# A change to a kernel

A Trainium2 kernel in raw Bass. Each change is traced through the code before it is run; then its result is given, and at the end why.

## The inputs

The reference program's inputs, by name, type and shape:

~~~text
x: float32 [32, 128, 512]
fside_16xSxS_0: float32 [16, 128, 128]
cond_64: float32 [32, 64]
mask_BxS_bk0: bool [32, 128]
mask_BxS_bf1: bool [32, 128]
L0_cond_g_in: float32 [512]
L0_cond_null_attn_bias: float32 [16]
L0_cond_Wq: float32 [512, 1024]
L0_cond_Wkv: float32 [512, 128]
L0_cond_Wo: float32 [1024, 512]
L0_cond_g_out: float32 [512]
L1_cond_g_norm: float32 [512]
L1_cond_Wq: float32 [512, 1024]
L1_cond_Wkv: float32 [512, 128]
L1_cond_q_scale: float32 [64]
L1_cond_k_scale: float32 [64]
L1_cond_null_attn_bias: float32 [16]
L1_cond_w0: float32 [1, 512]
L1_cond_b0: float32 [512]
L1_cond_g0: float32 [512]
L1_cond_w1: float32 [512, 512]
L1_cond_b1: float32 [512]
L1_cond_g1: float32 [512]
L1_cond_w2: float32 [512, 16]
L1_cond_b2: float32 [16]
L1_cond_Wout: float32 [1024, 512]
L1_cond_g_out: float32 [512]
~~~

## The kernel

This version passes the check below. Parts that the changes do not touch are left out, as marked.

~~~python
from contextlib import ExitStack
import concourse.bass as bass
from concourse import mybir
ALU = mybir.AluOpType
ACT = mybir.ActivationFunctionType
AX = mybir.AxisListType
F32 = mybir.dt.float32
F32R = mybir.dt.float32r
I32 = mybir.dt.int32
U8 = mybir.dt.uint8
P = 128
B = 32
D = 512
H = 16
DH = 64
INNER = H * DH
LAYERS = 2
N = LAYERS * B
KC = D // P
OC = INNER // P
QKV = INNER + 2 * DH
HALF = P // 2
LOW = P + 2
UP = HALF + 2
LOWS = 2 * LOW
GW = 2 * LOW + 2 * UP
PW = 2 * P + 2 * HALF
G = 4
HG = H // G
PARTS = [(0, 6), (6, 6), (12, 4)]
EPS = 1e-5
TINY = 1e-24
BIG = 1e38
FIRST, LAST = 3, B - 4
def low_blocks(t):
    return t[:, 0:LOWS].rearrange("p (e j) -> p e j", e=2)
def up_blocks(t):
    return t[:, LOWS:GW].rearrange("p (e j) -> p e j", e=2)
def block_columns(k):
    return (k * LOW, (k + 1) * LOW) if k < 2 else (LOWS + (k - 2) * UP, LOWS + (k - 1) * UP)
def part_columns(p):
    first, count = PARTS[p]
    return first * DH, QKV if p == len(PARTS) - 1 else (first + count) * DH
def count(m, d=0):
    layer, b = m
    return b + (layer * B + 1 + d)
def wait(e, sem, m, d=0, by=1):
    value = count(m, d) * by
    if not (isinstance(value, int) and value <= 0):
        e.wait_ge(sem, value)
def wait_in_layer1(e, sem, m, d=0):
    value = m[1] + (1 + d)
    if not (isinstance(value, int) and value <= 0):
        e.wait_ge(sem, value)
def step_count(at):
    return count(at(3)) if at(3) is not None else count(at(-1), 4)
def is_item(m, layer, b):
    return isinstance(m[1], int) and m == (layer, b)
def opens_layer(m):
    return is_item(m, m[0], 0)
def stream(e, step, between=None):
    def straight(first, last):
        for n in range(first, last):
            if between:
                between(n)
            step(lambda d, n=n: ((n + d) // B, (n + d) % B) if 0 <= n + d < N else None)
    straight(-3, FIRST)
    for layer in range(LAYERS):
        with e.Fori(FIRST, LAST + 1) as i:
            step(lambda d: (layer, i + d))
        straight(layer * B + LAST + 1, (layer + 1) * B + FIRST if layer + 1 < LAYERS else N + 1)
def build(nc, x, bias0, cond, mask0, mask1, g_in, null_bias, wq, wkv, wo, g_out, q_scale, k_scale,
          w0, b0, g0, w1, b1, g1, w2, b2, out):
    x_mid = nc.dram_tensor("x_mid", (B, P, D), F32, kind="Internal").ap()
    table = nc.dram_tensor("bias_table", (H, P, 2 * P), F32, kind="Internal").ap()
    x_of = [x, x_mid]
    out_of = [x_mid, out]
    with ExitStack() as ctx:
        def sb(name, shape, dt=F32):
            return ctx.enter_context(nc.sbuf_tensor(name, shape, dt))
        def psum(name):
            return ctx.enter_context(nc.psum_tensor(name, [P, 512], F32))
        def sem(name):
            return ctx.enter_context(nc.semaphore(name))
        def sems(name, n):
            return [sem(f"{name}{i}") for i in range(n)]
        wq_h = sb("wq_h", [P, KC, QKV], F32R)
        wq_l = sb("wq_l", [P, KC, QKV], F32R)
# ... lines 89 to 91 left out
        wo_raw = sb("wo_raw", [P, OC, D])
        bias = sb("bias", [P, LAYERS, G, GW])
        causal = sb("causal", [P, P])
        causal_low = sb("causal_low", [P, P])
        causal_up = sb("causal_up", [P, HALF])
        mask = sb("mask", [P, LAYERS, B, P], U8)
        g_in_sb = sb("g_in_sb", [P, LAYERS, KC])
        g_out_sb = sb("g_out_sb", [P, LAYERS, D])
        null_bias_sb = sb("null_bias_sb", [P, LAYERS, H])
        null_k = sb("null_k", [P, DH])
        null_k_col = sb("null_k_col", [P, 1])
        qs_col = sb("qs_col", [P, 1])
        ks_col = sb("ks_col", [P, 1])
        null_kn = sb("null_kn", [P, LAYERS])
        null_v = sb("null_v", [P, DH])
        null_v_col = sb("null_v_col", [P, 1])
# ... lines 108 to 124 left out
        var_eps = sb("var_eps", [P, 2])
# ... lines 126 to 184 left out
        net_step = sem("net_step")
# ... lines 186 to 191 left out
        var_eps_done = sem("var_eps_done")
        rstd_done = sem("rstd_done")
# ... lines 194 to 229 left out
        WQ_LOADS = [1, 1, 2]
        SMALL_LOADS = 12 + 2 * LAYERS
        BIAS_LOADS = 8
        ROW_LOADS = 2 * LAYERS
        NET_LOADS = 8
# ... lines 235 to 239 left out
        def _(e):
            def load_wq(layer):
                for p, (first, n) in enumerate(PARTS):
                    cols = slice(first * DH, (first + n) * DH)
                    e.dma_start(wq_raw[:, :, cols], wq[layer][:, cols].rearrange("(c p) n -> p c n", p=P))\
                        .then_inc(wq_loaded[p], 16)
                e.dma_start(wq_raw[:, :, INNER:QKV], wkv[layer].rearrange("(c p) n -> p c n", p=P))\
                    .then_inc(wq_loaded[2], 16)
            def load_wo(layer):
                e.dma_start(wo_raw[:, :, :], wo[layer].rearrange("(c p) n -> p c n", p=P)).then_inc(wo_loaded, 16)
            def row(v):
                return v.rearrange("(a n) -> a n", a=1)
            def small(dst, src, **how):
                e.dma_start(dst, src, **how).then_inc(small_loaded, 16)
# ... lines 254 to 266 left out
            def low_and_up(layer, pair):
                rows = slice(pair * HALF, (pair + 1) * HALF)
                groups = bias[rows, layer, :, :]
                low = groups[:, :, 0:LOWS].rearrange("p g (e j) -> p g e j", e=2)[:, :, :, 2:LOW]
                up = groups[:, :, LOWS:GW].rearrange("p g (e j) -> p g e j", e=2)[:, :, :, 2:UP]
                return low, up
            def load_bias0():
                heads = bias0.rearrange("(g r e) i j -> r i g e j", g=G, r=2)
                for pair in range(2):
                    low, up = low_and_up(0, pair)
                    for k in range(2):
                        e.dma_start(low[:, :, k, :], heads[pair, HALF:P, :, k, :]).then_inc(bias0_loaded, 16)
                        e.dma_start(up[:, :, k, :], heads[pair, 0:HALF, :, k, 0:HALF]).then_inc(bias0_loaded, 16)
            def load_bias1():
                line, head = 2 * P - 1, 2 * P * P
                for pair in range(2):
                    low, up = low_and_up(1, pair)
                    for dst, first, keys in ((low, HALF, P), (up, 0, HALF)):
                        for k in range(2):
                            shifted = bass.AP(table.tensor, (2 * pair + k) * head + first * line + P - 1,
                                              [[line, HALF], [HG * head, G], [1, keys]])
                            e.dma_start(dst[:, :, k, :], shifted).then_inc(bias1_loaded, 16)
            def step(at):
                if (m := at(-1)) is not None:
                    if is_item(m, 0, 0):
                        e.wait_ge(net_step, TABLE)
                    wait(e, x_out_ready, m, -1)
                    e.dma_start(x_res[:, :], x_of[m[0]][m[1]]).then_inc(res_loaded, 16)
                if (m := at(3)) is not None:
                    wait(e, xn_ready, m, -1)
                    if m[0] == 1:
                        e.wait_ge(x_stored, (m[1] + 1) * 16)
                    e.dma_start(x_in[:, :], x_of[m[0]][m[1]]).then_inc(x_loaded, 16)
                if (m := at(-1)) is not None:
                    wait(e, x_out_ready, m)
                    e.dma_start(out_of[m[0]][m[1]], x_out).then_inc(x_stored, 16)
            def between(n):
                if n == -2:
                    load_wq(0)
                if n == -1:
                    load_wo(0)
                    load_bias0()
                    for layer in range(LAYERS):
                        e.dma_start(g_out_sb[:, layer, :], row(g_out[layer]).broadcast_to([P, D])).then_inc(rows_loaded, 16)
                        m = (mask0, mask1)[layer].rearrange("(a b) s -> a b s", a=1)
# ... lines 312 to 327 left out
        def _(e):
# ... lines 329 to 336 left out
            def net_deviation(ve):
                e.wait_ge(net_step, ve)
                e.tensor_tensor(rstd[:, 0:1], var_eps[:, 0:1], minus_half[:, 0:1], ALU.pow).then_inc(net_step, 1)
            net_deviation(VE1)
            def blocks_of(layer, rows):
                groups = bias[rows, layer, :, :]
                return [groups[:, :, 0:LOWS].rearrange("p g (e j) -> p g e j", e=2),
                        groups[:, :, LOWS:GW].rearrange("p g (e j) -> p g e j", e=2)]
            def causal_masks():
# ... lines 346 to 360 left out
            def place_nulls():
                e.memset(mask_row[:, 0:2], 0.0)
                e.wait_ge(small_loaded, 16 * SMALL_LOADS)
                placed = 0
                for layer in range(LAYERS):
                    for blocks in blocks_of(layer, slice(0, P)):
                        last = e.memset(blocks[:, :, :, 1], -BIG)
                last.then_inc(nulls_placed, 1)
                for layer in range(LAYERS):
                    for pair in range(2):
                        rows = slice(pair * HALF, (pair + 1) * HALF)
                        of_pair = null_bias_sb[rows, layer, :].rearrange("p (g r e) -> p r g e", g=G, r=2)
                        for blocks in blocks_of(layer, rows):
# ... lines 374 to 377 left out
            def mask_bias0():
                e.wait_ge(bias0_loaded, 16 * BIAS_LOADS)
                e.wait_ge(causal_ready, 4)
                low, up = blocks_of(0, slice(0, P))
                for blocks, seen, keys in ((low, causal_low, P), (up, causal_up, HALF)):
                    keyed = blocks[:, :, :, 2:2 + keys]
                    for g in range(G):
                        last = e.tensor_tensor(keyed[:, g, :, :], keyed[:, g, :, :],
                                               seen[:, :].unsqueeze(1).broadcast_to([P, 2, keys]), ALU.add)
                last.then_inc(causal_ready, 1)
            def between(n):
                if n == -2:
                    causal_masks()
                    place_nulls()
                if n == -1:
                    for c in range(OC):
                        e.wait_ge(wo_h_ready, c + 1)
                        last = e.tensor_tensor(wo_l[:, c, :], wo_raw[:, c, :], wo_h[:, c, :].bitcast(F32), ALU.subtract)
                    last.then_inc(wo_ready, 2)
                    net_deviation(VE2)
                    mask_bias0()
            def masked_bias(m, g):
                if opens_layer(m):
                    if m[0] == 0:
                        e.wait_ge(causal_ready, 5)
                    else:
                        e.wait_ge(bias1_loaded, 16 * BIAS_LOADS)
                if g < 2:
                    wait(e, mask_ready, m)
                wait(e, s_ready[(g + 2) % G], m, -1 if g < 2 else 0)
                to, of = bias_g[:, g % 2, :], bias[:, m[0], g, :]
                e.tensor_tensor(low_blocks(to), low_blocks(of),
                                mask_row[:, :].unsqueeze(1).broadcast_to([P, 2, LOW]), ALU.add)
                e.tensor_tensor(up_blocks(to), up_blocks(of),
                                mask_row[:, 0:UP].unsqueeze(1).broadcast_to([P, 2, UP]), ALU.add)\
                    .then_inc(bias_ready[g], 1)
            def normalise(m, g):
                wait(e, rden_ready[g], m)
                wait(e, pt_psum[(g + 2) % G], m, -1 if g < 2 else 0)
                of, to, r = p_raw[:, g % 2, :], p_sb[:, g % 2, :], rden[:, HG * g:HG * (g + 1)].unsqueeze(2)
                e.tensor_tensor(to[:, 0:2 * P].rearrange("p (e j) -> p e j", e=2), low_blocks(of)[:, :, 2:LOW],
                                r[:, 0:2, :].broadcast_to([P, 2, P]), ALU.mult)
                e.tensor_tensor(to[:, 2 * P:PW].rearrange("p (e j) -> p e j", e=2), up_blocks(of)[:, :, 2:UP],
                                r[:, 2:4, :].broadcast_to([P, 2, HALF]), ALU.mult).then_inc(p_ready[g], 1)
            def norms(m, p):
                if m[0] == 0:
                    return
                first, n = PARTS[p]
                n += p == 2
                wait_in_layer1(e, q_sum[p], m)
                e.nop(nofuse=True)
                e.tensor_scalar(ssc[:, first:first + n], ss[:, first:first + n], TINY, None, ALU.max)\
                    .then_inc(q_clamp[p], 1)
                wait_in_layer1(e, q_clamp[p], m)
                e.tensor_tensor(rnorm[:, first:first + n], ssc[:, first:first + n], minus_half[:, 0:n], ALU.pow)\
                    .then_inc(q_norm[p], 1)
            def inverse_deviations(at):
                e.wait_ge(var_eps_done, step_count(at))
                e.tensor_tensor(rstd[:, :], var_eps[:, :], minus_half[:, 0:2], ALU.pow).then_inc(rstd_done, 1)
            def step(at):
                def on(d, stage, *which):
                    if at(d) is not None:
                        stage(at(d), *which)
                on(0, masked_bias, 2)
                on(0, normalise, 0)
                on(1, norms, 0)
                on(0, masked_bias, 3)
                on(1, norms, 1)
                on(0, normalise, 1)
                on(1, norms, 2)
                on(0, normalise, 2)
                on(1, masked_bias, 0)
                on(0, normalise, 3)
                on(1, masked_bias, 1)
                inverse_deviations(at)
            stream(e, step, between)
        @block.scalar
        def _(e):
            def net_load(dst, src):
                e.dma_start(dst, src).then_inc(net_loaded, 16)
            def row(v):
                return v.rearrange("(a n) -> a n", a=1).broadcast_to([P, D])
            net_load(w0_b, w0.broadcast_to([P, D]))
            net_load(b0_b, row(b0))
            net_load(g_b[0], row(g0))
            net_load(g_b[1], row(g1))
            net_load(b1_b, row(b1))
            net_load(w1_sb[:, :, :], w1.rearrange("(c p) n -> p c n", p=P))
            net_load(w2_sb[:, :, :], w2.rearrange("(c p) n -> p c n", p=P))
            net_load(b2_col[:, :], b2.rearrange("(h a) -> h a", a=1))
            def net_silu(gain, exp):
                e.wait_ge(net_step, gain)
                e.activation(net_e, net, ACT.Exp, scale=-1.0).then_inc(net_step, 1)
            def net_copy(tp, copy):
                e.wait_ge(net_step, tp)
                e.activation(net_t, bank_t[:, :].rearrange("p (c t) -> p c t", c=KC), ACT.Copy).then_inc(net_step, 1)
            def project_weights(layer, p):
                first, n = PARTS[p]
                lo, hi = first * DH, QKV if p == 2 else (first + n) * DH
                e.wait_ge(wq_loaded[p], 16 * WQ_LOADS[p] * (layer + 1))
                e.wait_ge(small_loaded, 16 * SMALL_LOADS)
                if layer:
                    e.wait_ge(q_psum[p], B)
                for c in range(KC):
                    e.activation(wq_h[:, c, lo:hi], wq_raw[:, c, lo:hi], ACT.Copy, scale=g_in_sb[:, layer, c:c + 1])\
                        .then_inc(wq_h_ready[p], 1)
                if p == 2 and layer == 0:
                    output_weights(0, 0)
                    output_weights(0, 1)
            def output_weights(layer, half):
                e.wait_ge(wo_loaded, 16 * (layer + 1))
                if layer:
                    e.wait_ge(wo_half[half], B)
                for c in range(4 * half, 4 * half + 4):
                    e.activation(wo_h[:, c, :], wo_raw[:, c, :], ACT.Copy).then_inc(wo_h_ready, 1)
            def split_xt(m):
                wait(e, xt_psum, m)
                wait(e, q_psum[2], m, -1)
                e.activation(xt_h[:, :, :], bank_t[:, :].rearrange("p (c t) -> p c t", c=KC), ACT.Copy)\
                    .then_inc(xt_h_ready, 1)
            def q_out(m, p):
                first, n = PARTS[p]
                wait(e, q_psum[p], m)
                if m[0] == 0:
                    wait(e, qt_psum[1], m, -1)
                    e.activation(q_nat[:, first * DH:(first + n) * DH], bank_q[p % 2][:, 0:n * DH], ACT.Copy)\
                        .then_inc(q_done[p] if p < 2 else q_copied, 1)
                else:
                    n += p == 2
                    wait_in_layer1(e, q_sum[(p + 2) % 3], m, 0 if p else -1)
                    e.activation(squares[:, 0:n * DH], bank_q[p % 2][:, 0:n * DH], ACT.Square)\
                        .then_inc(squares_ready[p], 1)
            def split_qt(m, half):
                wait(e, qt_psum[half], m)
                wait(e, s_psum[2 * half + 1], m, -1)
                e.activation(qt_h[:, 2 * half:2 * half + 2, :, :],
                             bank_t[:, :].rearrange("p (g u t) -> p g u t", g=2, u=2),
                             ACT.Copy).then_inc(qt_h_ready[half], 1)
            def split_kt(m):
                wait(e, kt_psum, m)
                wait(e, s_psum[3], m, -1)
                for half in range(2):
                    r = slice(half * DH, (half + 1) * DH)
                    last = e.activation(kt_h[r, half, 2:LOW], bank_t[r, 0:P], ACT.Copy)
                last.then_inc(kt_h_ready, 1)
            def split_v(m):
                wait(e, q_done[2], m)
                wait(e, pv_psum[1], m, -1)
                for half in range(2):
                    e.activation(v_h[:, half, half * DH:(half + 1) * DH], v_raw[:, :], ACT.Copy)
                for half in range(2):
                    r = slice(half * DH, (half + 1) * DH)
                    last = e.activation(v_h[r, 2, r], v_raw[0:HALF, :], ACT.Copy)
                last.then_inc(v_h_ready, 1)
            def exps(m, g):
                wait(e, neg_m_ready[g], m)
                wait(e, p_ready[(g + 2) % G], m, -1 if g < 2 else 0)
                for k in range(HG):
                    h = HG * g + k
                    lo, hi = block_columns(k)
                    last = e.activation(p_raw[:, g % 2, lo:hi], s_sb[:, g % 2, lo:hi], ACT.Exp,
                                        bias=neg_m[:, h:h + 1], accum_out=esum[:, h:h + 1])
                last.then_inc(exp_ready[g], 1)
            def split_pt(m, g):
                wait(e, pt_psum[g], m)
                wait(e, pv_psum[g // 2], m, -1)
                e.activation(pt_h[:, g, :], bank_p[:, 0:PW], ACT.Copy).then_inc(pt_h_ready[g], 1)
            def split_ot(m, half):
                wait(e, pv_psum[half], m)
                wait(e, wo_half[half], m, -1)
                e.activation(ot_h[:, 4 * half:4 * half + 4, :], bank_o[:, :].rearrange("p (c t) -> p c t", c=4),
                             ACT.Identity, bias=null_v_col[:, :]).then_inc(ot_h_ready[half], 1)
            def step(at):
                def on(d, stage, *which):
                    if at(d) is not None:
                        stage(at(d), *which)
                on(1, split_xt)
                on(1, start_weights)
                on(0, exps, 0)
                on(1, q_out, 0)
                on(1, next_weights, 0)
                on(0, exps, 1)
                on(1, q_out, 1)
                on(1, next_weights, 1)
                on(0, exps, 2)
                on(0, split_v)
                on(0, split_pt, 0)
                on(-1, split_ot, 1)
                on(1, q_out, 2)
                on(1, next_weights, 2)
                on(0, start_copy)
                on(1, split_qt, 0)
                on(1, start_exp)
                on(0, exps, 3)
                on(0, split_pt, 1)
                on(-1, next_output, 0)
                on(1, split_qt, 1)
                on(0, split_pt, 2)
                on(1, split_kt)
                on(0, split_ot, 0)
                on(0, split_pt, 3)
                on(-1, next_output, 1)
            def start_weights(m):
                if is_item(m, 0, 0):
                    project_weights(0, 2)
            def start_exp(m):
                if is_item(m, 0, 0):
                    net_silu(GAIN2, EXP2)
            def start_copy(m):
                if is_item(m, 0, 0):
                    net_copy(TP2, TCOPY2)
            def next_output(m, half):
                if is_item(m, 0, B - 1):
                    output_weights(1, half)
            def next_weights(m, p):
                if is_item(m, 0, B - 1):
                    project_weights(1, p)
            net_silu(GAIN1, EXP1)
# ... lines 596 to 600 left out
        def _(e):
# ... lines 602 to 606 left out
            e.wait_ge(small_loaded, 16 * SMALL_LOADS)
            e.tensor_scalar(null_kn[:, 0:1], null_k_col[:, :], DH ** -0.5, None, ALU.mult)
            e.tensor_tensor(ks_col[:, :], ks_col[:, :], qs_col[:, :], ALU.mult)
            e.tensor_tensor(nk_sq[:, :], null_k[:, :], null_k[:, :], ALU.mult).then_inc(nk_step, 1)
# ... lines 611 to 616 left out
            e.wait_ge(nk_step, 3)
            e.tensor_scalar(nk_ss[:, 0:1], nk_ss[:, 1:2], TINY, None, ALU.max).then_inc(nk_step, 1)
            e.wait_ge(consts_ready, 4)
            e.wait_ge(nk_step, 5)
            e.tensor_tensor(null_kn[:, 1:2], ks_col[:, :], nk_ss[:, 1:2], ALU.mult).then_inc(nk_step, 1)
            e.wait_ge(nk_step, 6)
            def project_weights(layer, p):
                first, n = PARTS[p]
                lo, hi = first * DH, QKV if p == 2 else (first + n) * DH
                if layer:
                    e.wait_ge(q_psum[p], B)
                for c in range(KC):
                    e.wait_ge(wq_h_ready[p], KC * layer + c + 1)
                    last = e.scalar_tensor_tensor(out=wq_l[:, c, lo:hi], in0=wq_raw[:, c, lo:hi],
                                                  scalar=g_in_sb[:, layer, c:c + 1],
                                                  in1=wq_h[:, c, lo:hi].bitcast(F32),
                                                  op0=ALU.mult, op1=ALU.subtract)
                last.then_inc(wq_ready[p], 1)
            def output_weights(layer, half):
                for c in range(4 * half, 4 * half + 4):
                    e.wait_ge(wo_h_ready, OC * layer + c + 1)
                    last = e.tensor_tensor(wo_l[:, c, :], wo_raw[:, c, :], wo_h[:, c, :].bitcast(F32), ALU.subtract)
                last.then_inc(wo_ready, 1)
            def net_norm(pre, st, mv, ve, rstd_step, cen, gain, g):
                e.wait_ge(net_step, pre)
                e.bn_stats(moments[:, 0, :], net).then_inc(net_step, 1)
                e.wait_ge(net_step, st)
                e.bn_aggr(mean_var[:, 0, :], moments[:, 0, :]).then_inc(net_step, 1)
                e.wait_ge(net_step, mv)
                e.tensor_scalar(var_eps[:, 0:1], mean_var[:, 0, 1:2], EPS, None, ALU.add).then_inc(net_step, 1)
                e.wait_ge(net_step, rstd_step)
                e.tensor_scalar(net, net, mean_var[:, 0, 0:1], rstd[:, 0:1], ALU.subtract, ALU.mult)\
                    .then_inc(net_step, 1)
                e.wait_ge(net_step, cen)
                e.tensor_tensor(net, net, g, ALU.mult).then_inc(net_step, 1)
            def net_silu(exp, plus, rec, quarters=range(4)):
                if 0 in quarters:
                    e.wait_ge(net_step, exp)
                    e.tensor_scalar(net_e, net_e, 1.0, None, ALU.add).then_inc(net_step, 1)
                    e.wait_ge(net_step, plus)
                for k in quarters:
                    part = net_e[:, k * P:(k + 1) * P]
                    last = e.reciprocal(part, part)
                if 3 in quarters:
                    last.then_inc(net_step, 1)
                    e.wait_ge(net_step, rec)
                    e.tensor_tensor(net, net, net_e, ALU.mult).then_inc(net_step, 1)
            def net_first_layer():
                e.wait_ge(net_loaded, 16 * NET_LOADS)
                e.wait_ge(consts_ready, 4)
                e.tensor_copy(pos[:, :], pos_i[:, :]).then_inc(net_step, 1)
                e.wait_ge(net_step, POS)
                e.scalar_tensor_tensor(out=net, in0=w0_b, scalar=pos[:, :], in1=b0_b, op0=ALU.mult, op1=ALU.add)\
                    .then_inc(net_step, 1)
                net_norm(PRE1, ST1, MV1, VE1, RSTD1, CEN1, GAIN1, g_b[0])
                net_silu(EXP1, PLUS1, REC1)
            def net_second_layer():
                e.wait_ge(net_step, MM1)
                e.tensor_tensor(net, bank_y[:, :], b1_b, ALU.add).then_inc(net_step, 1)
                net_norm(PRE2, ST2, MV2, VE2, RSTD2, CEN2, GAIN2, g_b[1])
            def net_table():
                e.wait_ge(net_step, MM2)
                e.memset(table_sb[:, P:2 * P], -BIG)
                e.tensor_scalar(table_sb[:, 0:P], bank_y[0:H, 0:P], b2_col[:, :], None, ALU.add).then_inc(net_step, 1)
            def x_stats(m):
                wait(e, x_loaded, m, by=16)
                e.bn_stats(moments[:, 0, :], x_in[:, :]).then_inc(x_moments, 1)
            def y_stats(m):
                wait(e, wo_half[1], m)
                e.bn_stats(moments[:, 1, :], bank_y[:, :]).then_inc(y_moments, 1)
            def means_variances(at):
                last = None
                for i, (d, stats) in enumerate(((3, x_moments), (-1, y_moments))):
                    if at(d) is not None:
                        wait(e, stats, at(d))
                        e.nop(nofuse=True)
                        last = e.bn_aggr(mean_var[:, i, :], moments[:, i, :])
                last.then_inc(mean_var_done, 1)
                e.wait_ge(mean_var_done, step_count(at))
                e.tensor_scalar(var_eps[:, :], mean_var[:, :, 1], EPS, None, ALU.add).then_inc(var_eps_done, 1)
            def ln_apply(m):
                wait(e, rstd_done, m)
                wait(e, xt_psum, m, -1)
                e.tensor_scalar(xn[:, :], x_in[:, :], mean_var[:, 0, 0:1], rstd[:, 0:1], ALU.subtract, ALU.mult)\
                    .then_inc(xn_ready, 1)
            def split_xt(m):
                wait(e, xt_h_ready, m)
                e.tensor_tensor(xt_l[:, :, :], bank_t[:, :].rearrange("p (c t) -> p c t", c=KC),
                                xt_h[:, :, :].bitcast(F32), ALU.subtract).then_inc(xt_ready, 1)
            def q_sums(m, p):
                if m[0] == 0:
                    return
                first, n = PARTS[p]
                n += p == 2
                wait_in_layer1(e, squares_ready[p], m)
                e.reduce_sum(ss[:, first:first + n], squares[:, 0:n * DH].rearrange("p (h d) -> p h d", h=n), AX.X)\
                    .then_inc(q_sum[p], 1)
            def q_scale_out(m, p):
                first, n = PARTS[p]
                bank = bank_q[p % 2]
# ... lines 717 to 725 left out
                if p < 2:
                    return
                k0, v0 = n * DH, (n + 1) * DH
                k2 = bank[:, k0:v0].unsqueeze(1).broadcast_to([P, 2, DH])
                wait(e, kt_psum, m, -1)
                if m[0] == 0:
                    wait(e, q_copied, m)
                    e.tensor_scalar(k_nat[:, :, :], k2, DH ** -0.5, None, ALU.mult)
                else:
                    e.scalar_tensor_tensor(out=k_nat[:, :, :], in0=k2, scalar=rnorm[:, H:H + 1],
                                           in1=k_mul[:, :].unsqueeze(1).broadcast_to([P, 2, DH]),
# ... lines 737 to 739 left out
            def split_qt(m, half):
                wait(e, qt_h_ready[half], m)
                gs = slice(2 * half, 2 * half + 2)
                e.tensor_tensor(qt_l[:, gs, :, :], bank_t[:, :].rearrange("p (g u t) -> p g u t", g=2, u=2),
                                qt_h[:, gs, :, :].bitcast(F32), ALU.subtract).then_inc(qt_ready[half], 1)
            def split_kt(m):
                wait(e, kt_h_ready, m)
                for half in range(2):
                    r = slice(half * DH, (half + 1) * DH)
                    last = e.tensor_tensor(kt_l[r, half, 2:LOW], bank_t[r, 0:P], kt_h[r, half, 2:LOW].bitcast(F32),
                                           ALU.subtract)
                if opens_layer(m):
                    null_key(m[0])
                else:
                    last.then_inc(kt_ready, 1)
            def null_key(layer):
                for half in range(2):
                    r = slice(half * DH, (half + 1) * DH)
                    last = e.tensor_copy(kt_h[r, half, 0:1], null_kn[r, layer:layer + 1])
                last.then_inc(nk_step, 1)
                e.wait_ge(nk_step, 7 + layer)
                for half in range(2):
                    r = slice(half * DH, (half + 1) * DH)
                    last = e.tensor_tensor(kt_l[r, half, 0:1], null_kn[r, layer:layer + 1],
                                           kt_h[r, half, 0:1].bitcast(F32), ALU.subtract)
                last.then_inc(kt_ready, 1)
            def split_v(m):
                wait(e, v_h_ready, m)
                for half in range(2):
                    r = slice(half * DH, (half + 1) * DH)
                    e.tensor_tensor(v_l[:, half, r], v_raw[:, :], v_h[:, half, r].bitcast(F32), ALU.subtract)
                for half in range(2):
                    r = slice(half * DH, (half + 1) * DH)
                    last = e.tensor_tensor(v_l[r, 2, r], v_raw[0:HALF, :], v_h[0:HALF, 0, 0:DH].bitcast(F32),
                                           ALU.subtract)
                last.then_inc(v_ready, 1)
            def take_mask(m):
                if opens_layer(m):
                    e.wait_ge(rows_loaded, 16 * ROW_LOADS)
                wait(e, bias_ready[3], m, -1)
                e.tensor_scalar(mask_row[:, 2:LOW], mask[:, m[0], m[1], :], -1.0, BIG, ALU.add, ALU.mult)\
                    .then_inc(mask_ready, 1)
            def scores(m, g):
                hs = slice(HG * g, HG * (g + 1))
                wait(e, s_psum[g], m)
                wait(e, bias_ready[g], m)
                wait(e, exp_ready[(g + 2) % G], m, -1 if g < 2 else 0)
                e.tensor_tensor(s_sb[:, g % 2, :], bank_s[g % 2][:, 0:GW], bias_g[:, g % 2, :], ALU.add)\
                    .then_inc(s_ready[g], 1)
                wait(e, s_ready[g], m)
                e.reduce_max(neg_m[:, HG * g:HG * g + 2], low_blocks(s_sb[:, g % 2, :]), AX.X, negate=True)
                e.reduce_max(neg_m[:, HG * g + 2:HG * g + 4], up_blocks(s_sb[:, g % 2, :]), AX.X, negate=True)\
                    .then_inc(neg_m_ready[g], 1)
            def sums(m, g):
                hs = slice(HG * g, HG * (g + 1))
                wait(e, exp_ready[g], m)
                e.reciprocal(rden[:, hs], esum[:, hs]).then_inc(rden_ready[g], 1)
            def split_pt(m, g):
                wait(e, pt_h_ready[g], m)
                e.tensor_tensor(pt_l[:, g, :], bank_p[:, 0:PW], pt_h[:, g, :].bitcast(F32), ALU.subtract)\
                    .then_inc(pt_ready[g], 1)
            def split_ot(m, half):
                cs = slice(4 * half, 4 * half + 4)
                wait(e, ot_h_ready[half], m)
                e.scalar_tensor_tensor(out=ot_l[:, cs, :], in0=bank_o[:, :].rearrange("p (c t) -> p c t", c=4),
                                       scalar=null_v_col[:, :], in1=ot_h[:, cs, :].bitcast(F32),
                                       op0=ALU.add, op1=ALU.subtract).then_inc(ot_ready[half], 1)
            def y_center(m):
                wait(e, mean_var_done, m, 4)
                e.scalar_tensor_tensor(out=y_t, in0=bank_y[:, :], scalar=mean_var[:, 1, 0:1], in1=g_out_sb[:, m[0], :],
                                       op0=ALU.subtract, op1=ALU.mult).then_inc(y_out_of_psum, 1)
            def y_finish(m):
                wait(e, rstd_done, m, 4)
                wait(e, y_out_of_psum, m)
                wait(e, res_loaded, m, by=16)
                wait(e, x_stored, m, -1, by=16)
                e.scalar_tensor_tensor(out=x_out, in0=y_t, scalar=rstd[:, 1:2], in1=x_res[:, :],
                                       op0=ALU.mult, op1=ALU.add).then_inc(x_out_ready, 1)
            def step(at):
                def on(d, stage, *which):
                    if at(d) is not None:
                        stage(at(d), *which)
                on(1, split_xt)
                on(0, scores, 0)
                on(2, ln_apply)
                on(2, start_first_part)
                on(1, start_weights)
                on(0, scores, 1)
                on(0, sums, 0)
                on(1, q_sums, 0)
                on(0, scores, 2)
                on(0, sums, 1)
                on(1, q_scale_out, 0)
                on(1, next_weights, 0)
                on(1, q_sums, 1)
                on(0, scores, 3)
                on(1, q_scale_out, 1)
                on(1, next_weights, 1)
                on(0, split_v)
                on(1, q_sums, 2)
                on(0, split_pt, 0)
                on(0, sums, 2)
                on(-1, split_ot, 1)
                on(0, start_table)
                on(1, split_qt, 0)
                on(1, start_silu, [0])
                on(1, q_scale_out, 2)
                on(1, next_weights, 2)
                on(0, split_pt, 1)
                on(-1, next_output, 0)
                on(0, sums, 3)
                on(1, take_mask)
                on(3, x_stats)
                on(1, split_qt, 1)
                on(1, start_silu, [1])
                on(0, split_pt, 2)
                on(-1, y_stats)
                on(1, split_kt)
                on(1, start_silu, [2, 3])
                means_variances(at)
                on(0, split_ot, 0)
                on(-1, y_center)
                on(0, split_pt, 3)
                on(-1, next_output, 1)
                on(-1, y_finish)
            def start_first_part(m):
                if is_item(m, 0, 0):
                    project_weights(0, 0)
            def start_weights(m):
                if is_item(m, 0, 0):
                    project_weights(0, 2)
                    net_second_layer()
            def start_silu(m, quarters):
                if is_item(m, 0, 0):
                    net_silu(EXP2, PLUS2, REC2, quarters)
            def start_table(m):
                if is_item(m, 0, 0):
                    net_table()
            def next_output(m, half):
                if is_item(m, 0, B - 1):
                    output_weights(1, half)
            def next_weights(m, p):
                if is_item(m, 0, B - 1):
                    project_weights(1, p)
            def between(n):
                if n == -1:
                    project_weights(0, 1)
# ... lines 887 to 889 left out
        def _(e):
            e.wait_ge(consts_ready, 4)
            def product(out, passes):
                for k, (a, b) in enumerate(passes):
                    last = e.matmul(out, a, b, start=(k == 0), stop=(k == len(passes) - 1))
                return last
            def net_transposes(silu, tp):
                e.wait_ge(net_step, silu)
                for c in range(KC):
                    last = e.transpose(bank_t[:, c * P:(c + 1) * P], net[:, c * P:(c + 1) * P], ident[:, :])
                last.then_inc(net_step, 1)
            net_transposes(SILU1, TP1)
            def start_product(m):
                if is_item(m, 0, 0):
                    e.wait_ge(net_step, TCOPY1)
                    product(bank_y[:, :], [(net_t[:, c, :], w1_sb[:, c, :]) for c in range(KC)]).then_inc(net_step, 1)
            def start_table(m):
                if is_item(m, 0, 0):
                    wait(e, xt_ready, m, 1)
                    net_transposes(SILU2, TP2)
                    e.wait_ge(net_step, TCOPY2)
                    product(bank_y[0:H, 0:P], [(w2_sb[:, c, :], net_t[:, c, :]) for c in range(KC)])\
                        .then_inc(net_step, 1)
            def transpose_x(m):
                wait(e, xn_ready, m)
                if opens_layer(m) and m[0] == 0:
                    e.wait_ge(net_step, TCOPY1)
                else:
                    wait(e, kt_ready, m, -1)
                for c in range(KC):
                    last = e.transpose(bank_t[:, c * P:(c + 1) * P], xn[:, c * P:(c + 1) * P], ident[:, :])
                last.then_inc(xt_psum, 1)
            def project(m, p):
# ... lines 923 to 928 left out
                elif p == 1:
                    wait(e, q_done[1], m, -1)
                else:
                    wait(e, q_done[0], m)
                passes = []
# ... lines 934 to 937 left out
            def transpose_q(m, half):
                if half == 0:
                    wait(e, q_done[0], m)
                    wait(e, q_done[1], m)
                    wait(e, xt_ready, m)
                else:
                    wait(e, q_done[2], m)
                    wait(e, qt_ready[0], m)
# ... lines 946 to 950 left out
            def transpose_k(m):
                wait(e, qt_ready[1], m)
                e.transpose(bank_t[:, 0:P], k_nat[:, :, :].rearrange("p a d -> p (a d)"), ident[:, :])\
                    .then_inc(kt_psum, 1)
            def scores(m, g):
                if g % 2 == 0:
                    wait(e, qt_ready[g // 2], m)
                if g == 0:
                    wait(e, kt_ready, m)
                wait(e, s_ready[(g + 2) % G], m, -1 if g < 2 else 0)
                for u, cols, seen in ((1, slice(0, LOWS), LOW), (0, slice(LOWS, GW), UP)):
                    qh, ql = (t[:, g, u, :] for t in (qt_h, qt_l))
                    kh, kl = (t[:, :, 0:seen] for t in (kt_h, kt_l))
                    out = bank_s[g % 2][:, cols].rearrange("p (e j) -> p e j", e=2)
                    last = product(out, [(qh, kh), (qh, kl), (ql, kh)])
                last.then_inc(s_psum[g], 1)
            def transpose_p(m, g):
                wait(e, p_ready[g], m)
                wait(e, pt_ready[(g + 3) % G], m, -1 if g == 0 else 0)
                for k in range(PW // P):
                    cols = slice(k * P, (k + 1) * P)
                    last = e.transpose(bank_p[:, cols], p_sb[:, g % 2, cols], ident[:, :])
                last.then_inc(pt_psum[g], 1)
            def attend(m, half):
                wait(e, pt_ready[2 * half + 1], m)
                if half == 0:
                    wait(e, v_ready, m)
                wait(e, ot_ready[1 - half], m, -1 if half == 0 else 0)
                gs = slice(2 * half, 2 * half + 2)
                o = bank_o[:, :].rearrange("p (g r u i) -> p g r u i", g=2, r=2, u=2)
                def passes(k):
                    cols = slice(k * P, (k + 1) * P)
                    blocks = [t[:, gs, cols].rearrange("p g (r i) -> p g r i", r=2) for t in (pt_h, pt_l)]
                    vh, vl = (t[:, k, :] for t in (v_h, v_l))
                    return [(vh, blocks[0]), (vl, blocks[0]), (vh, blocks[1])]
                product(o[:, :, :, 0, :], passes(2))
                product(o[:, :, :, 1, :], passes(0) + passes(1)).then_inc(pv_psum[half], 1)
            def output(m, c0, c1):
                if opens_layer(m) and c0 % 4 == 0:
                    e.wait_ge(wo_ready, 2 * m[0] + c0 // 4 + 1)
                if is_item(m, 0, 0) and c0 == 0:
                    e.wait_ge(net_step, TABLE)
                if c0 == 0:
                    wait(e, y_out_of_psum, m, -1)
                if c0 % 4 == 0:
                    wait(e, ot_ready[c0 // 4], m)
                for c in range(c0, c1):
                    for k, (a, b) in enumerate(((ot_h, wo_h), (ot_h, wo_l), (ot_l, wo_h))):
                        last = e.matmul(bank_y[:, :], a[:, c, :], b[:, c, :], start=(c == 0 and k == 0),
                                        stop=(c == OC - 1 and k == 2))
                if c1 % 4 == 0:
                    last.then_inc(wo_half[c1 // 4 - 1], 1)
            def step(at):
                def on(d, stage, *which):
                    if at(d) is not None:
                        stage(at(d), *which)
                on(0, scores, 0)
                on(1, transpose_x)
                on(1, start_product)
                on(0, scores, 1)
                on(-1, attend, 1)
                on(-1, output, 0, 2)
                on(1, project, 0)
                on(0, scores, 2)
                on(1, project, 1)
                on(0, transpose_p, 0)
                on(0, scores, 3)
                on(1, project, 2)
                on(0, start_table)
                on(1, transpose_q, 0)
                on(-1, output, 2, 4)
                on(0, transpose_p, 1)
                on(-1, output, 4, 6)
                on(1, transpose_q, 1)
                on(0, transpose_p, 2)
                on(0, attend, 0)
                on(-1, output, 6, 8)
                on(1, transpose_k)
                on(0, transpose_p, 3)
            stream(e, step)
_INS = ["x", "fside_16xSxS_0", "cond_64", "mask_BxS_bk0", "mask_BxS_bf1",
        "L0_cond_g_in", "L0_cond_null_attn_bias", "L0_cond_Wq", "L0_cond_Wkv", "L0_cond_Wo", "L0_cond_g_out",
        "L1_cond_g_norm", "L1_cond_Wq", "L1_cond_Wkv", "L1_cond_q_scale", "L1_cond_k_scale",
        "L1_cond_null_attn_bias", "L1_cond_w0", "L1_cond_b0", "L1_cond_g0", "L1_cond_w1", "L1_cond_b1",
        "L1_cond_g1", "L1_cond_w2", "L1_cond_b2", "L1_cond_Wout", "L1_cond_g_out"]
def kernel(**inputs):
    import numpy as _np
    import concourse.bacc as _bacc
    from concourse import mybir as _mybir
    from concourse.bass_utils import run_bass_kernel_spmd as _run
    nc = _bacc.Bacc("TRN2", target_bir_lowering=False, num_devices=1)
    arrays, a = {}, {}
    for name in _INS:
        v = _np.ascontiguousarray(inputs[name])
        arrays[f"in_{name}"] = v
        a[name] = nc.dram_tensor(f"in_{name}", v.shape, _mybir.dt.from_np(v.dtype), kind="ExternalInput").ap()
    out = nc.dram_tensor("out_x", (B, P, D), F32, kind="ExternalOutput").ap()
# ... lines 1048 to 1054 left out
    r = _run(nc, [arrays], core_ids=[0])
    return r.results[0]["out_x"]
~~~

## The check

Each version is built for the chip and then run in the instruction-level simulator with its race detector on. The run must end, and the outputs must be finite and agree with the reference within bounds. A version can fail by a data race, a semaphore race, a deadlock, NaN or inf, wrong values, a read of memory that it has not written, or a refusal by the build. The simulator fills memory that was never written with NaN and refuses most reads of bytes that still belong to an earlier tile.

## Change 1, to the kernel above

~~~diff
--- before.py
+++ after.py
@@ -68,7 +68,7 @@
     for layer in range(LAYERS):
         with e.Fori(FIRST, LAST + 1) as i:
             step(lambda d: (layer, i + d))
-        straight(layer * B + LAST + 1, (layer + 1) * B + FIRST if layer + 1 < LAYERS else N + 1)
+        straight(layer * B + LAST + 1, (layer + 1) * B + FIRST if layer + 1 < LAYERS else N + 2)
 def build(nc, x, bias0, cond, mask0, mask1, g_in, null_bias, wq, wkv, wo, g_out, q_scale, k_scale,
           w0, b0, g0, w1, b1, g1, w2, b2, out):
     x_mid = nc.dram_tensor("x_mid", (B, P, D), F32, kind="Internal").ap()
@@ -402,7 +402,7 @@
                         e.wait_ge(causal_ready, 5)
                     else:
                         e.wait_ge(bias1_loaded, 16 * BIAS_LOADS)
-                if g < 2:
+                if g == 1:
                     wait(e, mask_ready, m)
                 wait(e, s_ready[(g + 2) % G], m, -1 if g < 2 else 0)
                 to, of = bias_g[:, g % 2, :], bias[:, m[0], g, :]
@@ -432,24 +432,26 @@
                 e.tensor_tensor(rnorm[:, first:first + n], ssc[:, first:first + n], minus_half[:, 0:n], ALU.pow)\
                     .then_inc(q_norm[p], 1)
             def inverse_deviations(at):
+                if at(3) is None and at(-1) is None:
+                    return
                 e.wait_ge(var_eps_done, step_count(at))
                 e.tensor_tensor(rstd[:, :], var_eps[:, :], minus_half[:, 0:2], ALU.pow).then_inc(rstd_done, 1)
             def step(at):
                 def on(d, stage, *which):
                     if at(d) is not None:
                         stage(at(d), *which)
-                on(0, masked_bias, 2)
+                on(0, masked_bias, 3)
                 on(0, normalise, 0)
                 on(1, norms, 0)
-                on(0, masked_bias, 3)
                 on(1, norms, 1)
                 on(0, normalise, 1)
                 on(1, norms, 2)
                 on(0, normalise, 2)
-                on(1, masked_bias, 0)
                 on(0, normalise, 3)
                 on(1, masked_bias, 1)
+                on(1, masked_bias, 0)
                 inverse_deviations(at)
+                on(1, masked_bias, 2)
             stream(e, step, between)
         @block.scalar
         def _(e):
@@ -556,15 +558,15 @@
                 on(0, exps, 0)
                 on(1, q_out, 0)
                 on(1, next_weights, 0)
+                on(0, split_v)
                 on(0, exps, 1)
                 on(1, q_out, 1)
                 on(1, next_weights, 1)
                 on(0, exps, 2)
-                on(0, split_v)
                 on(0, split_pt, 0)
-                on(-1, split_ot, 1)
                 on(1, q_out, 2)
                 on(1, next_weights, 2)
+                on(-1, split_ot, 1)
                 on(0, start_copy)
                 on(1, split_qt, 0)
                 on(1, start_exp)
@@ -685,6 +687,8 @@
                 wait(e, wo_half[1], m)
                 e.bn_stats(moments[:, 1, :], bank_y[:, :]).then_inc(y_moments, 1)
             def means_variances(at):
+                if at(3) is None and at(-1) is None:
+                    return
                 last = None
                 for i, (d, stats) in enumerate(((3, x_moments), (-1, y_moments))):
                     if at(d) is not None:
@@ -780,12 +784,12 @@
                 e.tensor_scalar(mask_row[:, 2:LOW], mask[:, m[0], m[1], :], -1.0, BIG, ALU.add, ALU.mult)\
                     .then_inc(mask_ready, 1)
             def scores(m, g):
-                hs = slice(HG * g, HG * (g + 1))
                 wait(e, s_psum[g], m)
                 wait(e, bias_ready[g], m)
                 wait(e, exp_ready[(g + 2) % G], m, -1 if g < 2 else 0)
                 e.tensor_tensor(s_sb[:, g % 2, :], bank_s[g % 2][:, 0:GW], bias_g[:, g % 2, :], ALU.add)\
                     .then_inc(s_ready[g], 1)
+            def maxima(m, g):
                 wait(e, s_ready[g], m)
                 e.reduce_max(neg_m[:, HG * g:HG * g + 2], low_blocks(s_sb[:, g % 2, :]), AX.X, negate=True)
                 e.reduce_max(neg_m[:, HG * g + 2:HG * g + 4], up_blocks(s_sb[:, g % 2, :]), AX.X, negate=True)\
@@ -820,36 +824,43 @@
                     if at(d) is not None:
                         stage(at(d), *which)
                 on(1, split_xt)
+                on(1, start_weights)
                 on(0, scores, 0)
-                on(2, ln_apply)
-                on(2, start_first_part)
-                on(1, start_weights)
+                on(0, maxima, 0)
                 on(0, scores, 1)
+                on(-2, y_center)
+                on(0, maxima, 1)
                 on(0, sums, 0)
                 on(1, q_sums, 0)
                 on(0, scores, 2)
-                on(0, sums, 1)
+                on(0, split_v)
+                on(0, maxima, 2)
                 on(1, q_scale_out, 0)
                 on(1, next_weights, 0)
                 on(1, q_sums, 1)
+                on(-2, y_finish)
                 on(0, scores, 3)
+                on(2, ln_apply)
+                on(2, start_first_part)
+                on(1, start_net)
+                on(0, sums, 1)
+                on(1, take_mask)
                 on(1, q_scale_out, 1)
                 on(1, next_weights, 1)
-                on(0, split_v)
                 on(1, q_sums, 2)
+                on(0, sums, 2)
+                on(0, maxima, 3)
                 on(0, split_pt, 0)
-                on(0, sums, 2)
                 on(-1, split_ot, 1)
                 on(0, start_table)
+                on(1, q_scale_out, 2)
+                on(1, next_weights, 2)
                 on(1, split_qt, 0)
                 on(1, start_silu, [0])
-                on(1, q_scale_out, 2)
-                on(1, next_weights, 2)
                 on(0, split_pt, 1)
                 on(-1, next_output, 0)
+                on(3, x_stats)
                 on(0, sums, 3)
-                on(1, take_mask)
-                on(3, x_stats)
                 on(1, split_qt, 1)
                 on(1, start_silu, [1])
                 on(0, split_pt, 2)
@@ -858,16 +869,16 @@
                 on(1, start_silu, [2, 3])
                 means_variances(at)
                 on(0, split_ot, 0)
-                on(-1, y_center)
                 on(0, split_pt, 3)
                 on(-1, next_output, 1)
-                on(-1, y_finish)
             def start_first_part(m):
                 if is_item(m, 0, 0):
                     project_weights(0, 0)
             def start_weights(m):
                 if is_item(m, 0, 0):
                     project_weights(0, 2)
+            def start_net(m):
+                if is_item(m, 0, 0):
                     net_second_layer()
             def start_silu(m, quarters):
                 if is_item(m, 0, 0):
@@ -1004,12 +1015,11 @@
                 def on(d, stage, *which):
                     if at(d) is not None:
                         stage(at(d), *which)
-                on(0, scores, 0)
                 on(1, transpose_x)
                 on(1, start_product)
+                on(0, scores, 0)
                 on(0, scores, 1)
                 on(-1, attend, 1)
-                on(-1, output, 0, 2)
                 on(1, project, 0)
                 on(0, scores, 2)
                 on(1, project, 1)
@@ -1017,15 +1027,16 @@
                 on(0, scores, 3)
                 on(1, project, 2)
                 on(0, start_table)
+                on(-1, output, 0, 2)
                 on(1, transpose_q, 0)
                 on(-1, output, 2, 4)
                 on(0, transpose_p, 1)
                 on(-1, output, 4, 6)
                 on(1, transpose_q, 1)
                 on(0, transpose_p, 2)
-                on(0, attend, 0)
                 on(-1, output, 6, 8)
                 on(1, transpose_k)
+                on(0, attend, 0)
                 on(0, transpose_p, 3)
             stream(e, step)
 _INS = ["x", "fside_16xSxS_0", "cond_64", "mask_BxS_bk0", "mask_BxS_bf1",
~~~

### Trace

1. The hunks, in order.
 - `stream`: the final straight run ends at `N + 2`, adding step n = 65 on every engine.
 - `masked_bias`: the `mask_ready` wait stays only for g = 1.
 - `inverse_deviations`, and later `means_variances`: return if `at(3)` and `at(-1)` are both None.
 - Pow engine `step`: bias order becomes 3(n), then 1, 0, `inverse_deviations`, 2 of n+1; `norms` 1 moves ahead of `normalise` 1.
 - Scalar `step`: `split_v` moves before `exps` 1, and `split_ot` 1 after `q_out` 2.
 - Vector: `scores` loses `hs` and its reductions, which become `maxima` (s_sb, neg_m).
 - Vector `step`: `y_center` and `y_finish` become d = -2; `take_mask`, `ln_apply`, `sums`, `split_v`, `x_stats`, `q_scale_out` 2 move; `net_second_layer` moves into `start_net`.
 - Tensor `step`: `transpose_x` before `scores` 0; `output` 0,2 after `project` 2; `attend` 0 after `transpose_k`.

2. Step counts at the ends. Step n has at(3) = n+3, and every step from -3 to 64 increments `mean_var_done`, `var_eps_done` and `rstd_done` once, so after step n each is n+4. At n = 64, at(3) is None and at(-1) = 63, so `step_count` = 64+4 = 68, which agrees. At n = 65 both are None; without the early return `last` would be None. Both functions return, and only `y_center`(63) and `y_finish`(63) run, waiting `mean_var_done` and `rstd_done` at count(63)+4 = 68. Both are met.

3. Does `y_center` one step later read overwritten statistics? Step n reads mean_var[:,1] of item n-2, written by step n-1's `bn_aggr`; the wait is (n-1)+4 = n+3, that step's count. The next `bn_aggr` comes later in step n on the same queue, behind `y_finish`'s wait for `y_out_of_psum`(n-2). For item 0 it is step 2, value 5; for item 30, step 32, value 35. `y_finish` reads rstd[:,1] at `rstd_done` n+3; the next pow waits `var_eps_done` n+4, which Vector posts after `y_finish` and `ln_apply`. The Trainium skill's page "PSUM — Partial Sum Buffer" calls the VectorE queue strict FIFO. So rstd is not replaced early.

4. Is var_eps overwritten while the pow still reads it, now that `y_finish` serves an older item? `ln_apply`(n+2) waits `rstd_done` count(n+2) = n+3 before step n's var_eps write. At n = 62 to 64 there is no at(2), but `y_finish`(n-2) waits (n-1)+4 = n+3. Every step with a predecessor is covered.

5. bank_y. `output` at c0 = 0 for n-1 waits `y_out_of_psum`(n-2), posted by `y_center` in Vector step n. That needs only `scores` 0 and 1 and earlier results; Tensor has issued those scores before `output`. At step 1, item 0 instead waits `net_step` TABLE, given in Vector step 0. No simultaneous bank access and no cycle.

6. Residual and store. Sync step n waits `x_out_ready`(n-2), loads x_res(n-1), waits `xn_ready`(n+2), loads x_in(n+3), waits `x_out_ready`(n-1), stores. Vector step n does `y_finish`(n-2), `ln_apply`(n+2), then `x_stats`(n+3). In Vector step n+1, `y_finish`(n-1) needs res_loaded(n-1), issued in Sync step n, and x_stored(n-2), issued in Sync step n-1. Each is ahead of its consumer. Item 63's store is released by step 65. x_mid reads: item (1,0) loads at step 29 with x_stored ≥ 16, long met. Sync now trails, so a weight load in `between` could be late; lines 312 to 327, which hold the layer-1 loads, are left out, so their placement cannot be checked.

7. Mask and bias. On the pow engine, `masked_bias` 1 of n+1 comes first and waits `mask_ready`; 0, 2 and 3 follow that wait on the same queue. `take_mask`(n+1) overwrites mask_row after `bias_ready[3]`(n), the last of 1, 0, 2, 3. GPSIMD completion needs all eight cores, each working its queue in order, so earlier reads are finished as well. Slots: 1 waits `s_ready[3]`(n), 0 waits `s_ready[2]`(n), 2 waits `s_ready[0]`(n+1), 3 waits `s_ready[1]`(n+1). Could 2 at the end of step n stall Vector's step n? It stands after `inverse_deviations`, and its successor is 3 of the next step, so Vector can finish step n and post `scores` 0. At n = -1 the pow `between` has already run.

8. `maxima`. s_sb slot 0: scores 0, maxima 0, then scores 2 after `exp_ready[0]`; slot 1 likewise, scores 3 after `exp_ready[1]`, and scores 1 of the next item after `exp_ready[3]`, which needs maxima 3. Each `maxima` waits its own `s_ready`, covering the same-engine read. neg_m for g was read by the previous item's exps, already awaited through rden and p_ready.

9. Cross-engine cycle in layer 1, middle step. Vector: `q_sums` 0 needs ACT `q_out` 0, from `project` 0. ACT `split_v` needs `pv_psum[1]`(n-1), from `attend` 1, ahead of `project` 0. `scores` 2 needs exps 0; `split_v` precedes exps 1, so maxima 2 is not blocking it. `q_scale_out` 0 needs norms 0, behind `normalise` 0, which needs `sums` 0, earlier. norms 1 needs only `q_sums` 1, earlier. `scores` 3 needs Tensor past `transpose_p` 0, fed by `normalise` 0. `q_sums` 2 needs `q_out` 2, behind exps 2 and `split_pt` 0: p_ready[0] and pt_psum[0] exist. norms 2 sits behind `normalise` 1, needing `sums` 1, earlier than `q_scale_out` 2. ACT `split_ot` 1 comes before `split_qt` 0 and Vector matches. exps 3 needs maxima 3, placed before `split_pt` 0. `attend` 0 needs `qt_ready[1]` through `transpose_k`, given before `split_ot` 0. No loop appears.

10. v_raw. `q_scale_out` 2 of n+1 refills it (the deciding lines are partly left out); Vector's `split_v`(n) waits `v_h_ready`, hence ACT's reads, and stands earlier. v_h itself is rewritten only after `pv_psum[1]`(n-1).

11. Network start, n = -1. `net_second_layer` writes moments[0], mean_var[0], var_eps[0] and has rstd[0] replaced. `start_net` remains after `ln_apply`(item 1) and before `x_stats`(item 2). Its MM1 comes from `start_product`, after `transpose_x`(item 0). RSTD2 comes from `between(-1)` on the pow engine, whose wo_h waits are met by ACT's `project_weights(0, 2)`. `take_mask`(0) before `q_scale_out` 1 needs only rows issued in Sync `between(-1)`. At step 0, `start_table` waits `xt_ready`(1), then TCOPY2 from ACT after `q_out` 2, which `project` 2 feeds.

12. Could y_t's longer life collide with an alias? Its allocation is in the left-out lines; the printed lines show only `y_center` writing it, and the network ends in step 0, before the first use at step 2.

13. Weighing: the riskiest access is the statistics read one step later, closed by `wait(e, mean_var_done, m, 4)` before the read and, before the overwrite in the later `means_variances`, by `wait(e, y_out_of_psum, m)` in `y_finish`, with `wait(e, rstd_done, m)` guarding var_eps. No race or cycle was found in the printed lines. What remains is unseen Sync loads and aliases. The forecast is that the version passes.

Verdict before the run: it passes the check (chance of passing: 80 in 100).

### Result

The version passed the check. It also gave the right result on a Trainium2 chip.

## Why change 1 passed

A near version failed with a data race:

~~~text
RaceCondition: Single-core race (core 0)
WRITE(var_eps) without proper synchronization with prior op READ(var_eps) which is Pool instruction #34, but this WRITE is only synchronized with Pool instructions through #12.
Prior Instruction I-301 :  PL TensorTensor wait:S[var_eps_done]>=2 out=[dt.float32@rstd_set:[[2, 128], [1, 2]]] in=[dt.float32@var_eps_set:[[2, 128], [1, 2]], dt.float32@minus_half_set:[[8, 128], [1, 2]]] op=AluOpType.pow  update:S[rstd_done]++1
[cut]
~~~

From that version to this one:

~~~diff
--- before.py
+++ after.py
@@ -843,4 +843,5 @@
                 on(2, ln_apply)
                 on(2, start_first_part)
+                on(1, start_net)
                 on(0, sums, 1)
                 on(1, take_mask)
@@ -877,4 +878,6 @@
                 if is_item(m, 0, 0):
                     project_weights(0, 2)
+            def start_net(m):
+                if is_item(m, 0, 0):
                     net_second_layer()
             def start_silu(m, quarters):
~~~

The weak spot is `var_eps`, shared by the network and the item statistics. Pool's step -2 runs `e.wait_ge(var_eps_done, step_count(at))` with value 2 and reads both columns; the message's prior operation shows exactly `wait:S[var_eps_done]>=2`. In step -1, `net_second_layer` calls `net_norm`, which writes `var_eps[:, 0:1]`. Its `net_step` waits do not cover that Pool read.

What covers it is `ln_apply` of item 1: `wait(e, rstd_done, m)` waits for 2, the count that the step -2 pow posts. In the passing version `on(1, start_net)` stands after `on(2, ln_apply)` on the Vector queue, so the network's write follows the read.

The near version kept `net_second_layer()` inside `start_weights`, ahead of `ln_apply`. The write is then ordered with Pool only "through #12", while the read is "#34". The message does not name the writing line; likely it is the network's `tensor_scalar`. The kernel before the change had `start_weights` after `ln_apply`, which protected the same line.

By the code, the early order would also replace `mean_var[:, 0, :]` before item 1's `ln_apply` read it (the message does not report this). The rule, from the code and the message: a write needs a wait covering the other engine's latest read.

The trace in hindsight. Step 11 decided it: `start_net` stays after `ln_apply`(item 1) and before `x_stats`(item 2). Step 4 supplied the wait, `rstd_done` at n+3, which is 2 at n = -1; step 11 did not join that wait to the network's `var_eps` write.

Step 1 is false in "`norms` 1 moves ahead of `normalise` 1": it already stood there, and in that place only `masked_bias` 3 moved, to the front. It does not affect the verdict.

Step 8 takes a long way round in "already awaited through rden and p_ready". Vector's reuse of `neg_m` is closed directly by `wait(e, exp_ready[g], m)` in `sums`. The printed Vector code waits on `rden_ready` and `p_ready` only indirectly, for example by `pt_h_ready[g]` in `split_pt`.

Step 6 guessed that the left-out lines "hold the layer-1 loads". Steps 10 and 12 rested partly on left-out lines, and step 11's mask rows too. The pass settles these doubts for the check, and the right result on the chip agrees.

To carry over. When a change reorders stages that share a statistics buffer with one-time setup work, check that the setup's write still follows, on its own queue, the wait that covers the other engine's last read of that buffer.
